# A change to a kernel

A Trainium2 kernel in Tile for eight cores. Each change is traced through the code before it is run; then its result is given, and at the end why.

## The inputs

From the reference program:

~~~python
kernel_name = 'mk_adj_preln_d2_adj_r2_7ee320'
~~~

The reference program's inputs, by name, type and shape, before any split over the cores:

~~~text
x: bfloat16 [8192, 128]
adj: bfloat16 [8192, 8192]
L0_gnn_W: bfloat16 [128, 128]
L0_gnn_b: bfloat16 [128]
L1_gnn_gcn_w: bfloat16 [128, 128]
L1_gnn_gcn_b: bfloat16 [128]
L1_gnn_ln_g: bfloat16 [128]
L1_gnn_ln_b: bfloat16 [128]
L1_gnn_w_in: bfloat16 [128, 512]
L1_gnn_conv_w: bfloat16 [256, 4]
L1_gnn_conv_b: bfloat16 [256]
L1_gnn_w_xp: bfloat16 [256, 40]
L1_gnn_w_dt: bfloat16 [8, 256]
L1_gnn_b_dt: bfloat16 [256]
L1_gnn_A_log: bfloat16 [256, 16]
L1_gnn_D_skip: bfloat16 [256]
L1_gnn_w_out: bfloat16 [256, 128]
~~~

## The kernel

This version passes the check below.

~~~python
from collections import deque
import numpy as np
import concourse.bass as bass
import concourse.tile as tile
from concourse import mybir
from concourse.masks import make_identity
BF = mybir.dt.bfloat16
F32 = mybir.dt.float32
AF = mybir.ActivationFunctionType
ALU = mybir.AluOpType
PSUM = bass.MemoryType.PSUM
def input_shard_spec():
    return {}
def kernel(tc, ins, outs):
    nc = tc.nc
    V, S, G, T = nc.vector, nc.scalar, nc.gpsimd, nc.tensor
    x, adj, out = ins["x"], ins["adj"], outs[0]
    W0, b0 = ins["L0_gnn_W"], ins["L0_gnn_b"]
    gcn_w, gcn_b = ins["L1_gnn_gcn_w"], ins["L1_gnn_gcn_b"]
    ln_g, ln_b = ins["L1_gnn_ln_g"], ins["L1_gnn_ln_b"]
    w_in, conv_w, conv_b = ins["L1_gnn_w_in"], ins["L1_gnn_conv_w"], ins["L1_gnn_conv_b"]
    w_xp, w_dt, b_dt = ins["L1_gnn_w_xp"], ins["L1_gnn_w_dt"], ins["L1_gnn_b_dt"]
    A_log, D_skip, w_out = ins["L1_gnn_A_log"], ins["L1_gnn_D_skip"], ins["L1_gnn_w_out"]
    S.preload_act_table_set("natural_log_exp_and_others")
    pid = nc.sync.partition_id()
    waves = [[0], [1], [2, 3], [4, 5], [6, 7]]
    pairs = [[0, 1], [2, 3], [4, 5], [6, 7]]
    NW = len(waves)
    wof = {b: (w, j) for w, bl in enumerate(waves) for j, b in enumerate(bl)}
    NB = [len(bl) for bl in waves]
    rv = [nc.dram_tensor(f"rv{b}", [4, 16, 8, 128], BF, kind="Internal") for b in range(8)]
    bcr = [nc.dram_tensor(f"bcr{b}", [32, 8, 128], BF, kind="Internal") for b in range(8)]
    oall = [nc.dram_tensor(f"oall{b}", [8, 128, 128], BF, kind="Internal") for b in range(8)]
    mask_c = nc.inline_tensor(np.array([[0.0]] + [[1.0]] * 7, np.float32))
    per = tc.alloc_tile_pool(name="per", bufs=1)
    big = tc.alloc_tile_pool(name="big", bufs=1)
    BB = 64 * 128 * 2
    adjT = [big.tile([128, 64, NB[w] * 128], BF, name=f"adjT{w}", offset=waves[w][0] * BB) for w in range(NW)]
    haloT = per.tile([128, 64, 24], BF, name="haloT")
    h2all = per.tile([128, 8, 1024], BF, name="h2all")
    x1 = per.tile([128, 8, 128], F32, name="x1")
    ident = per.tile([128, 128], BF, name="ident")
    identf = per.tile([128, 128], F32, name="identf")
    yr = [per.tile([128, 2, 128], BF, name=f"yr{b}") for b in range(8)]
    drecv = [y[0:8, :, :].rearrange("p h t -> p (h t)").bitcast(F32) for y in yr]
    epsc = per.tile([128, 2], F32, name="epsc")
    WT = per.tile([128, 128], BF, name="WT")
    gw = per.tile([128, 128], BF, name="gw")
    b0bc = per.tile([128, 128], BF, name="b0bc")
    Wk = per.tile([128, 4, 256], BF, name="Wk")
    wz = per.tile([128, 256], BF, name="wz")
    wbc = per.tile([128, 2, 32], BF, name="wbc")
    wo = per.tile([128, 2, 128], BF, name="wo")
    vec = per.tile([128, 14], F32, name="vec")
    vb = per.tile([128, 9], BF, name="vb")
    Asc = per.tile([128, 4], F32, name="Asc")
    mask = per.tile([128, 1], F32, name="mask")
    selY = per.tile([128, 32], BF, name="selY")
    Cm = per.tile([128, 128], BF, name="Cm")
    J1 = per.tile([128, 128], BF, name="J1")
    dinv_own = per.tile([128, 8], F32, name="dinv_own")
    dinv = per.tile([128, 8, 8], F32, name="dinv")
    rr = per.tile([128, 8], F32, name="rr")
    h3h = per.tile([128, 24], BF, name="h3h")
    W2 = per.tile([128, 2, 256], BF, name="W2")
    mb = per.tile([128, 1], F32, name="mb")
    SO = 7 * BB
    wnat = big.tile([128, 128], BF, name="wnat", offset=SO)
    wxc = big.tile([128, 256], BF, name="wxc", offset=SO + 256)
    cwb = big.tile([128, 1024], BF, name="cwb", offset=SO + 768)
    wxp = big.tile([128, 2, 40], BF, name="wxp", offset=SO + 3072)
    wdt = big.tile([8, 256], BF, name="wdt", offset=SO + 3328)
    wxT = big.tile([8, 2, 128], BF, name="wxT", offset=SO + 3840)
    av = big.tile([128, 4], BF, name="av", offset=SO + 2816)
    ae = big.tile([128, 4], F32, name="ae", offset=SO + 2848)
    gb, gv, bv = vec[:, 0:1], vec[:, 1:2], vec[:, 2:3]
    cb, ncb, zb, nzb, bdt, Dk = vec[:, 3:5], vec[:, 5:7], vec[:, 7:9], vec[:, 9:11], vec[:, 11:13], vb[:, 5:7]
    hp = tc.alloc_tile_pool(name="hp", bufs=1)
    hall = hp.tile([128, 8, 1024], BF, name="hall")
    xo = hp.tile([128, 8, 128], BF, name="xo")
    h0 = hp.tile([128, 8, 128], BF, name="h0")
    shared = [hall[:], h2all[:]] + [y[:] for y in yr]
    shared += [t[:, :, :, :] for t in rv] + [t[:, :, :] for t in bcr] + [t[:, :, :] for t in oall]
    with tc.collective(replica_groups=[list(range(8))], shared_outs=shared, sems=16 + 4 * 8) as cc, tc.manual_schedule():
        sems = list(cc.sems)
        make_identity(nc, ident[:])
        make_identity(nc, identf[:])
        V.memset(epsc[:, 0:1], 1e-5)
        V.memset(epsc[:, 1:2], 1e-9)
        V.memset(J1[:], 1.0 / 128)
        G.tensor_tensor(Cm[:], ident[:], J1[:], op=ALU.subtract)
        idv = ident[:].rearrange("p (g d) -> p g d", g=4)
        G.tensor_add(selY[:], idv[:, 0, :], idv[:, 1, :])
        G.tensor_add(selY[:], selY[:], idv[:, 2, :])
        G.tensor_add(selY[:], selY[:], idv[:, 3, :])
        with tc.tile_pool(name="warm", bufs=1, space=PSUM) as wps:
            wt_ = wps.tile([128, 128], BF, name="wt_")
            for _ in range(40):
                T.transpose(wt_[:], ident[:], ident[:])
        def rstd(dst, src, eps):
            S.activation(dst, src, AF.Ln, bias=epsc[:, 0:1] if eps == 1e-5 else epsc[:, 1:2])
            S.activation(dst, dst, AF.Exp, scale=-0.5)
        lp = tc.alloc_tile_pool(name="ln0", bufs=1)
        xv = x[:, :].rearrange("(b c p) m -> c p b m", c=8, p=128)
        nc.sync.dma_start(out=xo[:], in_=xv[bass.ds(pid, 1)].rearrange("c p b m -> (c p) b m"))
        def layer0_norm():
            st = lp.tile([128, 8, 6], F32, name="st")
            mv = lp.tile([128, 8, 2], F32, name="mv")
            for b in range(8):
                V.bn_stats(out=st[:, b, :], in_=xo[:, b, :])
            for b in range(8):
                V.bn_aggr(out=mv[:, b, :], in_=st[:, b, :])
            for b in range(8):
                V.tensor_scalar(h0[:, b, :], xo[:, b, :], mv[:, b, 0:1], 0.0, op0=ALU.subtract, op1=ALU.max)
            S.activation(rr[:], mv[:, :, 1], AF.Ln, bias=epsc[:, 0:1])
            S.activation(rr[:], rr[:], AF.Copy, scale=-0.5)
        def send_h0(p):
            sl = slice(p * 256, p * 256 + 256)
            sm_ = sems[0] if p == 0 else sems[12 + p]
            inc = cc.remote_dma_broadcast_einops(hall[:, :, sl], h0[:, 2 * p:2 * p + 2, :].rearrange("p b f -> p (b f)"),
                                                 remote_sem=sm_, repeat="R p c -> S p R c")
            cc.wait_inc(sm_, inc, acquire=[hall[:, :, sl]])
        Av = A_log[:, :].rearrange("(h s p) (g i) -> s h g p i", h=2, s=8, g=4)
        small = deque([
            (wnat[:], W0[:, :]),
            (cwb[:], conv_w[:, :].rearrange("c k -> (c k)").unsqueeze(0).to_broadcast([128, 1024])),
            (wxc[:], w_in[:, 0:256]),
            (wxp[:], w_xp[:, :].rearrange("(h p) c -> p h c", h=2)),
            (wdt[:], w_dt[:, :]),
            (vb[:, 2:3], ln_b[:].unsqueeze(1)),
            (wz[:], w_in[:, 256:512]),
            (vb[:, 3:5], conv_b[:].rearrange("(h p) -> p h", h=2)),
            (vb[:, 0:1], gcn_b[:].unsqueeze(1)),
            (vb[:, 1:2], ln_g[:].unsqueeze(1)),
            (vb[:, 7:9], b_dt[:].rearrange("(h p) -> p h", h=2)),
        ] + [(av[g * 32 + h * 16:g * 32 + h * 16 + 16, :], Av[bass.ds(pid, 1), h, g, :, :].rearrange("s p i -> (s p) i"))
             for g in range(4) for h in range(2)] + [
            (mask[:], mask_c[bass.ds(pid, 1), :].to_broadcast([128, 1])),
            (b0bc[:], b0[:].unsqueeze(0).to_broadcast([128, 128])),
            (gw[:], gcn_w[:, :]),
            (vb[:, 5:7], D_skip[:].rearrange("(h p) -> p h", h=2)),
            (wo[:], w_out[:, :].rearrange("(h p) c -> p h c", h=2)),
        ])
        def load_small():
            if small:
                o, i = small.popleft()
                nc.sync.dma_start(out=o, in_=i)
        def setup_compute(ps, ps2):
            T.transpose(ps[:, 0:64].bitcast(BF), wnat[:], ident[:])
            for h in range(2):
                T.transpose(ps2[0:8, h * 64:h * 64 + 64].bitcast(BF), wxp[:, h, 0:8], ident[:])
            V.tensor_copy(WT[:], ps[:, 0:64].bitcast(BF))
            V.tensor_copy(wxT[:].rearrange("p h c -> p (h c)"), ps2[0:8, 0:128].bitcast(BF))
            cwv = cwb[:].rearrange("p (c k) -> p k c", k=4)
            for k in range(4):
                G.tensor_tensor(Wk[:, k, :], wxc[:], cwv[:, k, :], op=ALU.mult)
            for h in range(2):
                for w in range(2):
                    G.tensor_copy(wbc[:, h, :].rearrange("p (g w i) -> p w g i", g=4, w=2)[:, w, :, :],
                                  wxp[:, h, 8 + 16 * w:24 + 16 * w].rearrange("p (g i) -> p g i", g=4))
        def setup_w2(ps, h, j):
            T.matmul(ps[:, 0:128], lhsT=wxT[:, h, :], rhs=wdt[:, j * 128:(j + 1) * 128], start=True, stop=True)
            V.tensor_copy(W2[:, h, j * 128:(j + 1) * 128], ps[:, 0:128])
        def setup_vec():
            G.tensor_copy(vec[:, 0:3], vb[:, 0:3])
            G.tensor_copy(bdt, vb[:, 7:9])
            S.activation(ae[:], av[:], AF.Exp)
            V.tensor_scalar(Asc[:], ae[:], -1.0, 0.0, op0=ALU.mult, op1=ALU.add)
            V.tensor_scalar(mb[:], mask[:], -1.0, bv, op0=ALU.add, op1=ALU.mult)
        def setup_bias(ps):
            lb = vb[:, 2:3]
            for h in range(2):
                for tap in range(4):
                    T.matmul(ps[:, h:h + 1], lhsT=Wk[:, tap, h * 128:(h + 1) * 128], rhs=lb, start=(tap == 0), stop=(tap == 3))
            for h in range(2):
                T.matmul(ps[:, 2 + h:3 + h], lhsT=wz[:, h * 128:(h + 1) * 128], rhs=lb, start=True, stop=True)
            V.tensor_tensor(cb, ps[:, 0:2], vb[:, 3:5], op=ALU.add)
            V.tensor_copy(zb, ps[:, 2:4])
            V.tensor_scalar(ncb, cb, -1.0, 0.0, op0=ALU.mult, op1=ALU.add)
            V.tensor_scalar(nzb, zb, -1.0, 0.0, op0=ALU.mult, op1=ALU.add)
        adv = adj[:, :].rearrange("(b c p) m -> c b p m", c=8, p=128)
        adh = adj[:, :].rearrange("(a q) m -> a q m", q=128)
        acc0 = tc.alloc_tile_pool(name="acc0", bufs=1, space=PSUM)
        a0 = acc0.tile([128, 8, 128], F32, name="a0")
        npool = tc.alloc_tile_pool(name="nat", bufs=5)
        sm = tc.alloc_tile_pool(name="sm", bufs=2)
        tps = tc.alloc_tile_pool(name="tp", bufs=2, space=PSUM)
        dps = tc.alloc_tile_pool(name="dps", bufs=2, space=PSUM)
        def hblk(c, b):
            return hall[:, c, b * 128:(b + 1) * 128]
        def arhs(q, b):
            w, j = wof[b]
            return adjT[w][:, q, j * 128:(j + 1) * 128]
        started = set()
        def mm0(s, p):
            bank = p // 4
            first = bank not in started
            started.add(bank)
            for c in range(8):
                T.matmul(a0[:, p, :], lhsT=hblk(c, s), rhs=arhs(s * 8 + c, p), start=first and c == 0,
                         stop=(s == 7 and c == 7), skip_group_check=True)
        pend = deque()
        def drain(n):
            while pend and n > 0:
                mm0(*pend.popleft())
                n -= 1
        dps_t = {}
        dsums = {}
        def load(b, kc):
            nt = npool.tile([128, 2048], BF, name="nt")
            cs = slice(kc * 2048, kc * 2048 + 2048)
            nc.sync.dma_start(out=nt[:], in_=adv[bass.ds(pid, 1), b, :, cs].rearrange("a p m -> (a p) m"))
            return nt
        hnat = big.tile([24, 8192], BF, name="hnat", offset=6 * BB)
        def load_halo():
            nc.sync.dma_start(out=hnat[0:3, :], in_=adh[bass.ds((pid + 63) % 64, 1), 125:128, :].rearrange("a p m -> (a p) m"))
            nc.sync.dma_start(out=hnat[3:24, :], in_=adh[bass.ds(pid + 7, 7, step=8), 125:128, :])
        jkA = h2all[:, 0:2, :].rearrange("p c f -> p (c f)")
        jkD = h2all[:, 2:4, :].rearrange("p c f -> p (c f)")
        def degree(b, kc, nt):
            if kc == 0:
                dsums[b] = sm.tile([128, 5], F32, name="dp")
            dp = dsums[b]
            if kc == 3:
                V.tensor_scalar(jkD[:, 0:1280], nt[:, 0:1280], 1.0, 0.0, op0=ALU.mult, op1=ALU.add, accum_out=dp[:, 3:4])
                S.activation(jkA[:, 0:768], nt[:, 1280:2048], AF.Copy, accum_out=dp[:, 4:5])
            elif kc == 0:
                fd = h2all[:, 4 + b % 2, :]
                G.tensor_tensor(fd, nt[:, 0:1024], nt[:, 1024:2048], op=ALU.add)
            else:
                S.activation(jkA, nt[:], AF.Copy, accum_out=dp[:, kc:kc + 1])
            if kc == 1:
                S.activation(jkA[:, 0:1024], h2all[:, 4 + b % 2, :], AF.Copy, accum_out=dp[:, 0:1])
        pts = {}
        def transp(b, kc, nt):
            pt = tps.tile([128, 16, 128], BF, name="pt")
            pts[b, kc] = pt
            rows = 128 if b < 8 else 24
            for c in range(16):
                o = c * 128 + (kc * 2048 if b == 8 else 0)
                T.transpose(pt[:, c, 0:rows], nt[0:rows, o:o + 128], ident[0:rows, 0:rows])
        def evac(b, kc):
            pt = pts.pop((b, kc))
            qs = slice(kc * 16, kc * 16 + 16)
            if b < 8:
                w, j = wof[b]
                V.tensor_copy(adjT[w][:, qs, j * 128:(j + 1) * 128], pt[:])
            else:
                V.tensor_copy(haloT[:, qs, :], pt[:, :, 0:24])
        def sum_d(b):
            dsum = sm.tile([128, 1], F32, name="dsum")
            V.tensor_reduce(out=dsum[:], in_=dsums[b][:], op=ALU.add, axis=mybir.AxisListType.X)
            S.activation(dsum[:], dsum[:], AF.Ln, bias=epsc[:, 1:2])
            rss[b] = sm.tile([128, 1], F32, name="rs")
            S.activation(rss[b][:], dsum[:], AF.Exp, scale=-0.5, bias=rr[:, b:b + 1])
            S.activation(dinv_own[:, b:b + 1], dsum[:], AF.Exp, scale=-0.5)
        rss = {}
        def send_d(b):
            dr = dps.tile([128, 136], F32, name="dr")
            dps_t[b] = dr
            T.matmul(dr[0:1, 0:128], lhsT=rss[b][:], rhs=identf[:], start=True, stop=True)
            dsend = sm.tile([1, 128], F32, name="dsend")
            V.tensor_copy(dsend[:], dr[0:1, 0:128])
            inc = cc.remote_dma_broadcast_einops(drecv[b], dsend[:], remote_sem=sems[1 + b],
                                                 repeat="R p c -> S (R p) c")
            cc.wait_inc(sems[1 + b], inc, acquire=[drecv[b]])
        def recv_d(b):
            dr = dps_t[b]
            T.transpose(dr[:, 128:136], drecv[b], identf[0:8, 0:8])
            V.tensor_copy(dinv[:, b, :], dr[:, 128:136])
            if b == 7:
                for c in range(8):
                    V.tensor_scalar(hblk(c, b), hblk(c, b), dinv[:, b, c:c + 1], 0.0, op0=ALU.mult, op1=ALU.add)
            else:
                hb = hall[:, :, b * 128:(b + 1) * 128]
                G.tensor_tensor(hb, hb, dinv[:, b, :].unsqueeze(2).to_broadcast([128, 8, 128]), op=ALU.mult)
        known, loaded = [], []
        def know(b):
            known.append(b)
            for p in loaded:
                pend.append((b, p))
        def have(b):
            loaded.append(b)
            for k in known:
                pend.append((k, b))
        nts = {}
        order = [(b, kc) for b in range(8) for kc in range(4)]
        nload = 0
        def load_upto(n):
            nonlocal nload
            while nload < min(n, 32):
                nts[order[nload]] = load(*order[nload])
                nload += 1
        load_upto(4)
        layer0_norm()
        send_h0(0)
        load_halo()
        for t, (b, kc) in enumerate(order):
            load_upto(t + 1)
            nt = nts.pop((b, kc))
            degree(b, kc, nt)
            if kc == 3:
                sum_d(b)
            transp(b, kc, nt)
            if kc == 0 and b > 0:
                send_d(b - 1)
            drain(1 + (t % 2 if t < 28 else 1))
            evac(b, kc)
            if kc == 2 and b > 0:
                recv_d(b - 1)
            if kc == 3:
                have(b)
                if b > 0:
                    know(b - 1)
            if kc == 2 and b in (0, 2, 4):
                send_h0(b // 2 + 1)
            load_upto(t + 5)
            load_small()
            if t == 3:
                for k2 in range(4):
                    transp(8, k2, hnat)
                    evac(8, k2)
            if (b, kc) == (2, 3):
                setup_compute(dps.tile([128, 136], F32, name="dr"), dps.tile([128, 136], F32, name="dr"))
            if 12 <= t < 16:
                setup_w2(dps.tile([128, 136], F32, name="dr"), (t - 12) // 2, t % 2)
            if (b, kc) == (4, 2):
                setup_bias(dps.tile([128, 136], F32, name="dr"))
            if (b, kc) == (5, 2):
                setup_vec()
        while small:
            load_small()
        rest = sorted(pend, key=lambda sp: sp[1] // 4)
        pend.clear()
        pend.extend(rest)
        drain(1)
        send_d(7)
        drain(8)
        recv_d(7)
        drain(len([1 for sp in pend if sp[1] < 4]))
        st = lp.tile([128, 8, 6], F32, name="st1")
        mv = lp.tile([128, 8, 2], F32, name="mv1")
        h2 = h0
        for hf in range(2):
            drain(100 if hf else 0)
            for p in range(4 * hf, 4 * hf + 4):
                mm0(7, p)
            s0 = sm.tile([128, 4, 128], BF, name="s0")
            S.activation(s0[:], a0[:, 4 * hf:4 * hf + 4, :], AF.Copy)
            if hf == 0:
                s0a = s0
        for hf, s0 in ((0, s0a), (1, s0)):
            po = tps.tile([128, 4, 128], F32, name="po", tag="pt")
            for i in range(4):
                T.matmul(po[:, i, :], lhsT=s0[:, i, :], rhs=WT[:], start=True, stop=True)
            for i in range(4):
                b = hf * 4 + i
                tmp = sm.tile([128, 128], F32, name="tmp")
                V.scalar_tensor_tensor(tmp[:], po[:, i, :], dinv_own[:, b:b + 1], b0bc[:], op0=ALU.mult, op1=ALU.add)
                V.scalar_tensor_tensor(x1[:, b, :], tmp[:], 0.0, xo[:, b, :], op0=ALU.max, op1=ALU.add)
                V.bn_stats(out=st[:, b, :], in_=x1[:, b, :])
                V.bn_aggr(out=mv[:, b, :], in_=st[:, b, :])
                if i % 2 == 1:
                    pr = slice(b - 1, b + 1)
                    rstd(mv[:, pr, 1], mv[:, pr, 1], 1e-5)
                    for c in (b - 1, b):
                        V.tensor_scalar(h2[:, c, :], x1[:, c, :], mv[:, c, 0:1], 0.0, op0=ALU.subtract, op1=ALU.max)
                        S.activation(h2[:, c, :], h2[:, c, :], AF.Copy, scale=mv[:, c, 1:2])
                    p = b // 2
                    sl = slice(p * 256, p * 256 + 256)
                    inc = cc.remote_dma_broadcast_einops(h2all[:, :, sl], h2[:, b - 1:b + 1, :].rearrange("p b f -> p (b f)"),
                                                         remote_sem=sems[9 + p], repeat="R p c -> S p R c")
                    cc.wait_inc(sems[9 + p], inc, acquire=[h2all[:, :, sl]])
        for pool in (dps, tps, sm, npool, acc0, lp, hp):
            pool.release()
        fr = tc.alloc_tile_pool(name="fr", bufs=1)
        keep = tc.alloc_tile_pool(name="keep", bufs=1)
        sc = tc.alloc_tile_pool(name="sc", bufs=2)
        ps = tc.alloc_tile_pool(name="ps1", bufs=1, space=PSUM)
        uD, sz = {}, {}
        def front(w):
            bl, nb_ = waves[w], NB[w]
            n = nb_ * 128
            m = n + 24 if w == 0 else n
            a1 = ps.tile([128, 256], F32, name="a1")
            if w == 0:
                a1h = ps.tile([128, 256], F32, name="a1h", tag="H", bufs=2)
            for q in range(64):
                b, c = q // 8, q % 8
                T.matmul(a1[:, 0:n], lhsT=h2all[:, c, b * 128:(b + 1) * 128], rhs=adjT[w][:, q, :],
                         start=(q == 0), stop=(q == 63))
                if w == 0:
                    T.matmul(a1h[:, 0:24], lhsT=h2all[:, c, b * 128:(b + 1) * 128], rhs=haloT[:, q, :],
                             start=(q == 0), stop=(q == 63))
                if w >= 2 and q % 16 == 15 and q < 63:
                    yield
            yield
            s1 = fr.tile([128, 256], BF, name="s1")
            S.activation(s1[:, 0:n], a1[:, 0:n], AF.Copy)
            if w == 0:
                S.activation(s1[:, n:m], a1h[:, 0:24], AF.Copy)
            hps = ps.tile([128, 256], F32, name="hps", tag="H", bufs=2)
            T.matmul(hps[:, 0:m], lhsT=gw[:], rhs=s1[:, 0:m], start=True, stop=True)
            hr = fr.tile([128, 256], BF, name="hr")
            S.activation(hr[:, 0:m], hps[:, 0:m], AF.Relu, bias=gb)
            cen = ps.tile([128, 256], F32, name="cen", tag="H", bufs=2)
            T.matmul(cen[:, 0:m], lhsT=Cm[:], rhs=hr[:, 0:m], start=True, stop=True)
            sq = fr.tile([128, 256], BF, name="sq")
            S.activation(sq[:, 0:m], cen[:, 0:m], AF.Square)
            var = ps.tile([128, 256], F32, name="var", tag="H", bufs=2)
            T.matmul(var[:, 0:m], lhsT=J1[:], rhs=sq[:, 0:m], start=True, stop=True)
            rs = fr.tile([128, 256], F32, name="rs")
            rstd(rs[:, 0:m], var[:, 0:m], 1e-5)
            yield
            h3 = fr.tile([128, 2, 131], BF, name="h3")
            V.scalar_tensor_tensor(h3[:, 0:nb_, 3:131], cen[:, 0:n].rearrange("p (j t) -> p j t", t=128), gv,
                                   rs[:, 0:n].rearrange("p (j t) -> p j t", t=128), op0=ALU.mult, op1=ALU.mult)
            if w == 0:
                V.scalar_tensor_tensor(h3h[:], cen[:, n:m], gv, rs[:, n:m], op0=ALU.mult, op1=ALU.mult)
                V.tensor_scalar(h3h[:, 0:3], h3h[:, 0:3], mask[:, 0:1], mb[:, 0:1], op0=ALU.mult, op1=ALU.add)
            V.tensor_copy(h3[:, 0:nb_, 0:3], h3h[:, bl[0] * 3:bl[0] * 3 + nb_ * 3].rearrange("p (j r) -> p j r", r=3))
            xc = ps.tile([128, 2, 2, 128], F32, name="xc")
            zp = ps.tile([128, 2, 2, 128], F32, name="zp")
            for h in range(2):
                for j in range(nb_):
                    for tap in range(4):
                        T.matmul(xc[:, h, j, :], lhsT=Wk[:, tap, h * 128:(h + 1) * 128], rhs=h3[:, j, tap:tap + 128],
                                 start=(tap == 0), stop=(tap == 3))
            e1 = fr.tile([128, 2, 2, 128], F32, name="e1")
            e1v = e1[:, :, 0:nb_, :]
            for h in range(2):
                S.activation(e1[:, h, 0:nb_, :], xc[:, h, 0:nb_, :], AF.Exp, scale=-1.0, bias=ncb[:, h:h + 1])
            S.activation(e1v, e1v, AF.Ln, bias=1.0)
            S.activation(e1v, e1v, AF.Exp, scale=-1.0)
            for h in range(2):
                T.matmul(zp[:, h, 0:nb_, :], lhsT=wz[:, h * 128:(h + 1) * 128], rhs=h3[:, 0:nb_, 3:131], start=True, stop=True)
            yield
            u = fr.tile([128, 2, 2, 128], BF, name="u")
            for h in range(2):
                V.scalar_tensor_tensor(u[:, h, 0:nb_, :], xc[:, h, 0:nb_, :], cb[:, h:h + 1], e1[:, h, 0:nb_, :],
                                       op0=ALU.add, op1=ALU.mult)
            dtp = ps.tile([128, 2, 256], F32, name="dtp", tag="D")
            for j in range(2):
                for h in range(2):
                    T.matmul(dtp[:, j, 0:n], lhsT=W2[:, h, j * 128:(j + 1) * 128], rhs=u[:, h, 0:nb_, :], start=(h == 0), stop=(h == 1))
            dbc = ps.tile([32, 256], F32, name="dbc", tag="H", bufs=2)
            for h in range(2):
                T.matmul(dbc[:, 0:n], lhsT=wbc[:, h, :], rhs=u[:, h, 0:nb_, :], start=(h == 0), stop=(h == 1))
            ab = fr.tile([128, 2, 256], F32, name="ab")
            rl = fr.tile([128, 2, 256], F32, name="rl", tag="e1")
            for h in range(2):
                S.activation(ab[:, h, 0:n], dtp[:, h, 0:n], AF.Abs, bias=bdt[:, h:h + 1])
            S.activation(ab[:, :, 0:n], ab[:, :, 0:n], AF.Exp, scale=-1.0)
            S.activation(ab[:, :, 0:n], ab[:, :, 0:n], AF.Ln, bias=1.0)
            bcs = fr.tile([32, 2, 128], BF, name="bcs")
            S.activation(bcs[:, 0:nb_, :], dbc[:, 0:n].rearrange("p (j t) -> p j t", t=128), AF.Copy)
            for j, b in enumerate(bl):
                sm_ = sems[17 + 4 * b]
                inc = cc.remote_dma_broadcast_einops(bcr[b][:, :, :], bcs[:, j, :], remote_sem=sm_, repeat="R p t -> S p R t")
                cc.wait_inc(sm_, inc, acquire=[bcr[b][:, :, :]])
            yield
            for h in range(2):
                V.tensor_scalar(rl[:, h, 0:n], dtp[:, h, 0:n], bdt[:, h:h + 1], 0.0, op0=ALU.add, op1=ALU.max)
            dtw = fr.tile([128, 4, 2, 128], BF, name="dtw")
            V.tensor_tensor(dtw[:, 0:2, 0:nb_, :], ab[:, :, 0:n].rearrange("p h (j t) -> p h j t", t=128),
                            rl[:, :, 0:n].rearrange("p h (j t) -> p h j t", t=128), op=ALU.add)
            V.tensor_tensor(dtw[:, 2:4, 0:nb_, :], dtw[:, 0:2, 0:nb_, :], u[:, :, 0:nb_, :], op=ALU.mult)
            for j, b in enumerate(bl):
                sm_ = sems[16 + 4 * b]
                inc = cc.remote_dma_broadcast_einops(rv[b][:, :, :, :], dtw[:, :, j, :], remote_sem=sm_,
                                                     rearrange="R (S p) q t -> S q p R t", sizes=dict(p=16))
                cc.wait_inc(sm_, inc, acquire=[rv[b][:, :, :, :]])
            e2 = fr.tile([128, 2, 2, 128], F32, name="e2", tag="e1")
            e2v = e2[:, :, 0:nb_, :]
            for h in range(2):
                S.activation(e2[:, h, 0:nb_, :], zp[:, h, 0:nb_, :], AF.Exp, scale=-1.0, bias=nzb[:, h:h + 1])
            S.activation(e2v, e2v, AF.Ln, bias=1.0)
            S.activation(e2v, e2v, AF.Exp, scale=-1.0)
            yield
            uD[w] = keep.tile([128, 2, nb_, 128], BF, name=f"uD{w}")
            sz[w] = keep.tile([128, 2, nb_, 128], BF, name=f"sz{w}")
            for h in range(2):
                V.scalar_tensor_tensor(sz[w][:, h, :, :], zp[:, h, 0:nb_, :], zb[:, h:h + 1], e2[:, h, 0:nb_, :],
                                       op0=ALU.add, op1=ALU.mult)
            for h in range(2):
                G.tensor_tensor(uD[w][:, h, :, :], u[:, h, 0:nb_, :], Dk[:, h:h + 1].unsqueeze(2).to_broadcast([128, nb_, 128]), op=ALU.mult)
            yield
        hst, blk, ats, hcs, bbs, yps, ysbs, ops, obs = {}, {}, {}, {}, {}, {}, {}, {}, {}
        def scan_load(b):
            rvv = rv[b][:, :, :, :].rearrange("(x h) p r t -> (h p) x (r t)", x=2)
            bcv = bcr[b][:, :, :].rearrange("(g w i) r t -> g w i (r t)", w=2, g=4)
            dwt = sc.tile([128, 2, 1024], BF, name="dwt")
            BC = big.tile([128, 2, 4, 1024], BF, name=f"BC{b}", offset=(b % 2) * 2 * BB)
            for g in range(4):
                nc.sync.dma_start(out=dwt[g * 32:g * 32 + 32, :, :], in_=rvv)
            for wq in range(2):
                for g in range(4):
                    nc.sync.dma_start(out=BC[g * 32:g * 32 + 32, wq, :, :],
                                      in_=bcv[g, wq].unsqueeze(0).to_broadcast([32, 4, 1024]))
            blk[b] = (dwt, BC)
        def step_exp(n):
            b, i = n // 4, n % 4
            ats[n] = big.tile([128, 1024], F32, name=f"a{n}", offset=BB + (n % 3) * 4096)
            S.activation(ats[n][:], blk[b][0][:, 0, :], AF.Exp, scale=Asc[:, i:i + 1])
        def on_pool(n):
            return n % 2 == 1 and n >= 4
        def step_bb(n):
            b, i = n // 4, n % 4
            if on_pool(n):
                bbs[n] = big.tile([128, 1024], BF, name=f"bb{n}", offset=BB + 12288 + (n // 2 % 2) * 2048)
            else:
                bbs[n] = sc.tile([128, 1024], BF, name="bb", bufs=1)
            (G if on_pool(n) else V).tensor_tensor(bbs[n][:], blk[b][0][:, 1, :], blk[b][1][:, 0, i, :], op=ALU.mult)
        def step_scan(n):
            b, i = n // 4, n % 4
            if b % 2 == 0:
                h_ = sc.tile([128, 1024], BF, name=f"h{i}", bufs=1)
            else:
                h_ = big.tile([128, 1024], BF, name=f"hb{n}", offset=3 * BB + i * 2048)
            init = 0.0 if b == 0 else hst[n - 4][:, 1023:1024]
            V.tensor_tensor_scan(h_[:], ats[n][:], bbs[n][:], init, op0=ALU.mult, op1=ALU.add)
            hst[n] = h_
        def step_hc(n):
            b, i = n // 4, n % 4
            hcs[n] = sc.tile([128, 1024], BF, name="hc", bufs=3)
            G.tensor_tensor(hcs[n][:], hst[n][:], blk[b][1][:, 1, i, :], op=ALU.mult)
        def step_y(n):
            b, i = n // 4, n % 4
            if i == 0:
                yps[b] = ps.tile([32, 2, 512], F32, name="yp")
            for q in range(2):
                T.matmul(yps[b][:, q, :], lhsT=selY[:], rhs=hcs[n][:, q * 512:(q + 1) * 512], start=(i == 0), stop=(i == 3))
        def y_out(b):
            ysb = big.tile([32, 8, 128], BF, name=f"ysb{b}", offset=3 * BB + 8192 + (b % 2) * 2048)
            S.activation(ysb[:].rearrange("p r t -> p (r t)"), yps[b][:].rearrange("p q t -> p (q t)"), AF.Copy)
            sm_ = sems[18 + 4 * b]
            inc = cc.remote_dma_broadcast_einops(yr[b][:], ysb[:], remote_sem=sm_,
                                                 rearrange="R (h p) S t -> S (R p) h t", sizes=dict(h=2))
            cc.wait_inc(sm_, inc, acquire=[yr[b][:]])
        def tail_a(b):
            w, j = wof[b]
            gt = fr.tile([128, 2, 128], BF, name="gt")
            V.tensor_tensor(gt[:], yr[b][:], uD[w][:, :, j, :], op=ALU.add)
            V.tensor_tensor(gt[:], gt[:], sz[w][:, :, j, :], op=ALU.mult)
            ops[b] = ps.tile([128, 128], F32, name="op", tag="H", bufs=2)
            for h in range(2):
                T.matmul(ops[b][:], lhsT=gt[:, h, :], rhs=wo[:, h, :], start=(h == 0), stop=(h == 1))
        def tail_b(b):
            ob = fr.tile([128, 128], BF, name="ob")
            V.tensor_tensor(ob[:], ops[b][:], x1[:, b, :], op=ALU.add)
            sm_ = sems[19 + 4 * b]
            inc = cc.remote_dma_broadcast_einops(oall[b][:, :, :], ob[:], remote_sem=sm_, repeat="R p f -> S R p f")
            cc.wait_inc(sm_, inc, acquire=[oall[b][:, :, :]])
        def store(b):
            nc.sync.dma_start(out=out[b * 1024:(b + 1) * 1024, :].rearrange("(p r) f -> p (r f)", p=128),
                              in_=oall[b][:, :, :].rearrange("r p c -> (r p c)").rearrange("(q z) -> q z", q=128))
        fronts = [front(w) for w in range(NW)]
        def stages(*ws):
            for w in ws:
                next(fronts[w], None)
        stages(0, 0, 0, 0)
        stages(1)
        stages(0)
        scan_load(0)
        stages(0)
        stages(1)
        stages(2, 2)
        step_exp(0)
        step_exp(1)
        stages(1)
        todo = deque([(1, 2), (1, 2), (1, 2), (2,), (2,), (2,), (2, 3)] + [(3,)] * 7 + [(3, 4)] + [(4,)] * 8)
        for n in range(36):
            b, i = n // 4, n % 4
            if n < 32:
                if n >= 2:
                    step_y(n - 2)
                if i == 0 and b >= 2:
                    tail_a(b - 2)
                if i == 1 and b >= 2:
                    tail_b(b - 2)
                if n + 2 < 32:
                    step_exp(n + 2)
                if n >= 1:
                    step_hc(n - 1)
                if n + 2 < 32 and on_pool(n + 2):
                    step_bb(n + 2)
                if not on_pool(n):
                    step_bb(n)
                step_scan(n)
                if todo:
                    stages(*todo.popleft())
                if i == 1 and b >= 1:
                    y_out(b - 1)
                if i == 1 and b < 7:
                    scan_load(b + 1)
                if i == 3 and b >= 2:
                    store(b - 2)
        step_hc(31)
        step_y(30)
        step_y(31)
        y_out(7)
        tail_a(6)
        tail_b(6)
        tail_a(7)
        tail_b(7)
        store(6)
        store(7)
        for pool in (ps, sc, keep, fr):
            pool.release()
    big.release()
    per.release()
~~~

## The check

Each version is built for the chip and then run in the instruction-level simulator with its race detector on. The run must end, and the outputs must be finite and agree with the reference within bounds. A version can fail by a data race, a semaphore race, a deadlock, NaN or inf, wrong values, a read of memory that it has not written, or a refusal by the build. The simulator fills memory that was never written with NaN and refuses most reads of bytes that still belong to an earlier tile. Tile gives a tile its slot at its first write; tiles of one tag take their slots in the order in which the code first writes them, while other ready work may be reordered; a deadlock over slots is found when the kernel is built.

## Change 1, to the kernel above

~~~diff
--- before.py
+++ after.py
@@ -145,15 +145,17 @@
             if small:
                 o, i = small.popleft()
                 nc.sync.dma_start(out=o, in_=i)
-        def setup_compute(ps, ps2):
+        def setup_wt(ps):
             T.transpose(ps[:, 0:64].bitcast(BF), wnat[:], ident[:])
+            V.tensor_copy(WT[:], ps[:, 0:64].bitcast(BF))
+        def setup_compute(ps2):
             for h in range(2):
                 T.transpose(ps2[0:8, h * 64:h * 64 + 64].bitcast(BF), wxp[:, h, 0:8], ident[:])
-            V.tensor_copy(WT[:], ps[:, 0:64].bitcast(BF))
             V.tensor_copy(wxT[:].rearrange("p h c -> p (h c)"), ps2[0:8, 0:128].bitcast(BF))
+        def setup_wk(k):
             cwv = cwb[:].rearrange("p (c k) -> p k c", k=4)
-            for k in range(4):
-                G.tensor_tensor(Wk[:, k, :], wxc[:], cwv[:, k, :], op=ALU.mult)
+            G.tensor_tensor(Wk[:, k, :], wxc[:], cwv[:, k, :], op=ALU.mult)
+        def setup_wbc():
             for h in range(2):
                 for w in range(2):
                     G.tensor_copy(wbc[:, h, :].rearrange("p (g w i) -> p w g i", g=4, w=2)[:, w, :, :],
@@ -162,8 +164,8 @@
             T.matmul(ps[:, 0:128], lhsT=wxT[:, h, :], rhs=wdt[:, j * 128:(j + 1) * 128], start=True, stop=True)
             V.tensor_copy(W2[:, h, j * 128:(j + 1) * 128], ps[:, 0:128])
         def setup_vec():
-            G.tensor_copy(vec[:, 0:3], vb[:, 0:3])
-            G.tensor_copy(bdt, vb[:, 7:9])
+            V.tensor_copy(vec[:, 0:3], vb[:, 0:3])
+            V.tensor_copy(bdt, vb[:, 7:9])
             S.activation(ae[:], av[:], AF.Exp)
             V.tensor_scalar(Asc[:], ae[:], -1.0, 0.0, op0=ALU.mult, op1=ALU.add)
             V.tensor_scalar(mb[:], mask[:], -1.0, bv, op0=ALU.add, op1=ALU.mult)
@@ -181,11 +183,14 @@
         adv = adj[:, :].rearrange("(b c p) m -> c b p m", c=8, p=128)
         adh = adj[:, :].rearrange("(a q) m -> a q m", q=128)
         acc0 = tc.alloc_tile_pool(name="acc0", bufs=1, space=PSUM)
-        a0 = acc0.tile([128, 8, 128], F32, name="a0")
+        a0A = acc0.tile([128, 4, 128], F32, name="a0A")
+        a0B = acc0.tile([128, 2, 128], F32, name="a0B")
+        a0C = acc0.tile([128, 2, 128], F32, name="a0C")
+        a0 = [a0A[:, 0:2, :], a0A[:, 2:4, :], a0B[:], a0C[:]]
         npool = tc.alloc_tile_pool(name="nat", bufs=5)
         sm = tc.alloc_tile_pool(name="sm", bufs=2)
         tps = tc.alloc_tile_pool(name="tp", bufs=2, space=PSUM)
-        dps = tc.alloc_tile_pool(name="dps", bufs=2, space=PSUM)
+        dps = tc.alloc_tile_pool(name="dps", bufs=1, space=PSUM)
         def hblk(c, b):
             return hall[:, c, b * 128:(b + 1) * 128]
         def arhs(q, b):
@@ -193,18 +198,17 @@
             return adjT[w][:, q, j * 128:(j + 1) * 128]
         started = set()
         def mm0(s, p):
-            bank = p // 4
+            bank = (0, 0, 0, 0, 1, 1, 2, 2)[p]
             first = bank not in started
             started.add(bank)
             for c in range(8):
-                T.matmul(a0[:, p, :], lhsT=hblk(c, s), rhs=arhs(s * 8 + c, p), start=first and c == 0,
+                T.matmul(a0[p // 2][:, p % 2, :], lhsT=hblk(c, s), rhs=arhs(s * 8 + c, p), start=first and c == 0,
                          stop=(s == 7 and c == 7), skip_group_check=True)
         pend = deque()
         def drain(n):
             while pend and n > 0:
                 mm0(*pend.popleft())
                 n -= 1
-        dps_t = {}
         dsums = {}
         def load(b, kc):
             nt = npool.tile([128, 2048], BF, name="nt")
@@ -257,7 +261,6 @@
         rss = {}
         def send_d(b):
             dr = dps.tile([128, 136], F32, name="dr")
-            dps_t[b] = dr
             T.matmul(dr[0:1, 0:128], lhsT=rss[b][:], rhs=identf[:], start=True, stop=True)
             dsend = sm.tile([1, 128], F32, name="dsend")
             V.tensor_copy(dsend[:], dr[0:1, 0:128])
@@ -265,7 +268,7 @@
                                                  repeat="R p c -> S (R p) c")
             cc.wait_inc(sems[1 + b], inc, acquire=[drecv[b]])
         def recv_d(b):
-            dr = dps_t[b]
+            dr = dps.tile([128, 136], F32, name="dr")
             T.transpose(dr[:, 128:136], drecv[b], identf[0:8, 0:8])
             V.tensor_copy(dinv[:, b, :], dr[:, 128:136])
             if b == 7:
@@ -316,67 +319,80 @@
                 send_h0(b // 2 + 1)
             load_upto(t + 5)
             load_small()
-            if t == 3:
-                for k2 in range(4):
-                    transp(8, k2, hnat)
-                    evac(8, k2)
-            if (b, kc) == (2, 3):
-                setup_compute(dps.tile([128, 136], F32, name="dr"), dps.tile([128, 136], F32, name="dr"))
-            if 12 <= t < 16:
-                setup_w2(dps.tile([128, 136], F32, name="dr"), (t - 12) // 2, t % 2)
-            if (b, kc) == (4, 2):
+            if 4 <= t < 8:
+                transp(8, t - 4, hnat)
+                evac(8, t - 4)
+            if t == 9:
+                setup_compute(dps.tile([128, 136], F32, name="dr"))
+            if t == 10:
+                setup_wt(dps.tile([128, 136], F32, name="dr"))
+            if t in (9, 13):
+                setup_wk(t // 4 * 2 - 4)
+                setup_wk(t // 4 * 2 - 3)
+            if t == 17:
+                setup_wbc()
+            if t >= 12 and kc == 1 and t < 28:
+                setup_w2(dps.tile([128, 136], F32, name="dr"), (b - 3) // 2, (b - 3) % 2)
+            if t == 18:
                 setup_bias(dps.tile([128, 136], F32, name="dr"))
-            if (b, kc) == (5, 2):
+            if t == 29:
                 setup_vec()
         while small:
             load_small()
-        rest = sorted(pend, key=lambda sp: sp[1] // 4)
+        rest = sorted(pend, key=lambda sp: sp[1])
         pend.clear()
         pend.extend(rest)
         drain(1)
         send_d(7)
         drain(8)
         recv_d(7)
-        drain(len([1 for sp in pend if sp[1] < 4]))
         st = lp.tile([128, 8, 6], F32, name="st1")
         mv = lp.tile([128, 8, 2], F32, name="mv1")
         h2 = h0
-        for hf in range(2):
-            drain(100 if hf else 0)
-            for p in range(4 * hf, 4 * hf + 4):
-                mm0(7, p)
-            s0 = sm.tile([128, 4, 128], BF, name="s0")
-            S.activation(s0[:], a0[:, 4 * hf:4 * hf + 4, :], AF.Copy)
-            if hf == 0:
-                s0a = s0
-        for hf, s0 in ((0, s0a), (1, s0)):
-            po = tps.tile([128, 4, 128], F32, name="po", tag="pt")
-            for i in range(4):
+        def epi_copy(p):
+            s0 = sm.tile([128, 2, 128], BF, name="s0")
+            S.activation(s0[:], a0[p], AF.Copy)
+            return s0
+        def epi(p, s0):
+            bs = (2 * p, 2 * p + 1)
+            po = tps.tile([128, 2, 128], F32, name="po", tag="pt")
+            for i in range(2):
                 T.matmul(po[:, i, :], lhsT=s0[:, i, :], rhs=WT[:], start=True, stop=True)
-            for i in range(4):
-                b = hf * 4 + i
-                tmp = sm.tile([128, 128], F32, name="tmp")
-                V.scalar_tensor_tensor(tmp[:], po[:, i, :], dinv_own[:, b:b + 1], b0bc[:], op0=ALU.mult, op1=ALU.add)
-                V.scalar_tensor_tensor(x1[:, b, :], tmp[:], 0.0, xo[:, b, :], op0=ALU.max, op1=ALU.add)
+            tmp = sm.tile([128, 2, 128], F32, name="tmp")
+            for i, b in enumerate(bs):
+                V.scalar_tensor_tensor(tmp[:, i, :], po[:, i, :], dinv_own[:, b:b + 1], b0bc[:], op0=ALU.mult, op1=ALU.add)
+            for i, b in enumerate(bs):
+                V.scalar_tensor_tensor(x1[:, b, :], tmp[:, i, :], 0.0, xo[:, b, :], op0=ALU.max, op1=ALU.add)
+            for b in bs:
                 V.bn_stats(out=st[:, b, :], in_=x1[:, b, :])
+            for b in bs:
                 V.bn_aggr(out=mv[:, b, :], in_=st[:, b, :])
-                if i % 2 == 1:
-                    pr = slice(b - 1, b + 1)
-                    rstd(mv[:, pr, 1], mv[:, pr, 1], 1e-5)
-                    for c in (b - 1, b):
-                        V.tensor_scalar(h2[:, c, :], x1[:, c, :], mv[:, c, 0:1], 0.0, op0=ALU.subtract, op1=ALU.max)
-                        S.activation(h2[:, c, :], h2[:, c, :], AF.Copy, scale=mv[:, c, 1:2])
-                    p = b // 2
-                    sl = slice(p * 256, p * 256 + 256)
-                    inc = cc.remote_dma_broadcast_einops(h2all[:, :, sl], h2[:, b - 1:b + 1, :].rearrange("p b f -> p (b f)"),
-                                                         remote_sem=sems[9 + p], repeat="R p c -> S p R c")
-                    cc.wait_inc(sems[9 + p], inc, acquire=[h2all[:, :, sl]])
+            pr = slice(2 * p, 2 * p + 2)
+            rstd(mv[:, pr, 1], mv[:, pr, 1], 1e-5)
+            for b in bs:
+                V.tensor_scalar(h2[:, b, :], x1[:, b, :], mv[:, b, 0:1], 0.0, op0=ALU.subtract, op1=ALU.max)
+            for b in bs:
+                S.activation(h2[:, b, :], h2[:, b, :], AF.Copy, scale=mv[:, b, 1:2])
+            sl = slice(p * 256, p * 256 + 256)
+            inc = cc.remote_dma_broadcast_einops(h2all[:, :, sl], h2[:, pr, :].rearrange("p b f -> p (b f)"),
+                                                 remote_sem=sems[9 + p], repeat="R p c -> S p R c")
+            cc.wait_inc(sems[9 + p], inc, acquire=[h2all[:, :, sl]])
+        prev = None
+        for p in range(4):
+            drain(len([1 for sp in pend if sp[1] < 2 * p + 2]))
+            mm0(7, 2 * p)
+            mm0(7, 2 * p + 1)
+            cur = epi_copy(p)
+            if prev is not None:
+                epi(p - 1, prev)
+            prev = cur
+        epi(3, prev)
         for pool in (dps, tps, sm, npool, acc0, lp, hp):
             pool.release()
-        fr = tc.alloc_tile_pool(name="fr", bufs=1)
-        keep = tc.alloc_tile_pool(name="keep", bufs=1)
-        sc = tc.alloc_tile_pool(name="sc", bufs=2)
-        ps = tc.alloc_tile_pool(name="ps1", bufs=1, space=PSUM)
+        fr = tc.alloc_tile_pool(name="fr", bufs=1, reuse_waits="tile")
+        keep = tc.alloc_tile_pool(name="keep", bufs=1, reuse_waits="tile")
+        sc = tc.alloc_tile_pool(name="sc", bufs=2, reuse_waits="tile")
+        ps = tc.alloc_tile_pool(name="ps1", bufs=1, space=PSUM, reuse_waits="tile")
         uD, sz = {}, {}
         def front(w):
             bl, nb_ = waves[w], NB[w]
~~~

### Trace

1. Hunks in order.
 - `setup_compute` splits into `setup_wt`, `setup_compute`, `setup_wk`, `setup_wbc`.
 - `setup_vec` moves two copies from Pool to Vector.
 - `a0` becomes three PSUM tiles. `dps` goes to one buffer, and `mm0` gets a new bank map.
 - `send_d` and `recv_d` each take their own `dr`.
 - The halo transposes move to t=4..7. The setup calls move to t=9, 10, 13, 17, 18, 21, 25 and 29.
 - The epilogue runs per pair of blocks, with `s0` and `tmp` of two blocks each.
 - Four pools gain `reuse_waits="tile"`.

2. PSUM space. `a0A` is 4*128*4 = 2048 bytes, one bank. `a0B` and `a0C` are 1024 bytes each, padded to a bank each. `pt` is 16*128*2 = 4096 bytes, two banks, twice: four. `dr` is one. The sum is 3+4+1 = 8 banks, which is exactly what exists. `wps` closed earlier by its `with`.

3. Accumulation bits. Per the Trainium skill's PSUM page, a `first_mm` matmul clears the bits of the whole bank on the quadrants written. The map `(0, 0, 0, 0, 1, 1, 2, 2)[p]` gives one start per tile, on the first matmul issued there. Later groups in the bank use disjoint columns, find clear bits and overwrite. That is the allowed idiom. `a0[p // 2][:, p % 2, :]` for p=3 is `a0A[:, 2:4, :]` at index 1, so column block 3; for p=6 it is `a0C` at 0. All are correct.

4. Does pair 0's copy collide with pair 1's matmuls in `a0A`? `epi_copy(0)` reads `a0A` on Scalar, and the next `mm0` calls write the same bank from the PE. Both go through one tile, and Tile serialises two engines on one bank of a tensor. No start flag is raised again, so the partial sums of p=2,3 survive.

5. The pending list. It is sorted by `sp[1]`. Trip p=0 drains the entries below 2, then issues `mm0(7, 0)` and `mm0(7, 1)`; p=3 drains all entries below 8. The nine entries drained earlier come off the front and the count is taken on what remains. Every (s,p) pair is issued once, and `recv_d(7)` has scaled block 7 before any `mm0(7, ...)`.

6. `dr` with one buffer. At t=8 `send_d(1)` writes it and copies it out; at t=10 `recv_d(1)` takes it, then `setup_wt` takes it. Each use is a PE write followed by a Vector copy with nothing held across uses, so one slot does not block by itself.

7. Small loads. Entry t is issued at step t: `wnat` 0, `cwb` 1, `wxc` 2, `wxp` 3, `wdt` 4, `vb[:, 2:3]` 5, `wz` 6, `vb[:, 3:5]` 7, `vb[:, 7:9]` 10, `av` 11 to 18, `mask` 19. `setup_wk` at t=9 gives k = 9//4*2-4 = 0 and 1; t=13 gives 2 and 3. `setup_w2` runs at t=13, 17, 21, 25 as (0,0), (0,1), (1,0), (1,1). `setup_bias` at t=18 finds `Wk`, `wz` and `vb` in place. All inputs precede their readers. The Vector copies of `vb` into `vec` are legal SBUF copies.

8. Do the setup tiles still live when their bytes are taken? They lie at `SO = 7 * BB`, in the `big` pool. `adjT[4]` has offset 6*BB and is [128, 64, 256] bf16 = 32768 bytes, so it covers 6*BB to 8*BB, all of `wnat`, `wxc`, `cwb`, `wxp`, `wdt`, `wxT`, `av` and `ae`. Its first write is `evac(6, 0)` at t=24. Before the change the last user was `setup_vec` at (5,2), t=22, so every setup tile was finished. Now `setup_w2(1,1)` reads `wxT` and `wdt` at t=25, and `setup_vec` reads `av` and first writes `ae` at t=29.

9. The t=25 use first. `evac(6, 0)` on Vector must wait until `wxT` and `wdt` are let go, that is for the PE matmul at t=25. Before it the PE has `transp(6, 1)`, whose `pt` slot was freed by `evac(5, 3)`, and the drain of ready products. `dr` was emptied by `send_d(5)`'s copy, ahead of `evac(6, 0)` on Vector. The PE can therefore reach that matmul, and this alone is only a delay.

10. The t=29 use. `adjT[4]` waits for `av`, whose last reader is `S.activation(ae[:], av[:], AF.Exp)` at t=29. Scalar executes in order, and ahead of it stands `sum_d(6)` at t=27, whose `Ln` needs `V.tensor_reduce` of block 6. That reduce is queued on Vector behind `evac(6, 0)`. So Vector's evac waits for Scalar's t=29 instruction, and Scalar waits for Vector's reduce behind the evac.

11. A second cycle sits on the same line. `ae` is first written after `adjT[4]`, inside its bytes, so its slot needs `adjT[4]` released. `adjT[4]` is read until `front(4)`, far later, and its own first write waits for `av`, which that same activation must release. `tc.manual_schedule()` leaves no evident room to hoist the activation before t=24.

12. Could byte-level overlap excuse it? `av` at SO+2816 is 5*512+256, so it falls in the j=1 half of row q=37, written only by `evac(7, 2)` at t=30, after t=29. `wdt` is likewise touched first at t=26. If fixed-offset tiles were ordered only by touched bytes, no datum would be lost. But a tile takes its whole slot at its first write, so the stated rule is tile-level. The printed lines do not show how `offset=` is handled beyond that.

13. Remaining places. The halo transposes at t=4..7 read `hnat`, loaded before the loop, and finish before t=24. `s0` halves and `tmp` doubles, so `sm` does not grow. `h2` reuses `h0` after its sends. The body of `reuse_waits="tile"` is not printed; it names tile-level waits on pool reuse, and nothing printed contradicts the order.

14. Weighing. Arithmetic, banks and inputs hold. The one serious finding is `setup_vec` at t=29 against `adjT[4]`'s first write at t=24: a slot cycle through `av` and `ae`, on every schedule that keeps program order. The forecast is a deadlock, found at build. The doubt is whether overlapping offsets are tracked by bytes, in which case the version would pass.

Verdict before the run: it deadlocks (chance of passing: 27 in 100).

### Result

The version deadlocked.

~~~text
concourse.bass_interp.DeadlockException: Deadlock detected!
Tile adjT4_108 (needed by I-1211, InstTensorCopy from kernel.py::251) is waiting for a slot of tag 'offset=98304 bytes=32768 bufs=1 align_bytes=32' of pool 'big' (bufs=1); live tiles on the bytes of that tag's free slots: av_149.
Tile pt_1256 (needed by I-1257, InstMatmult from kernel.py::245) is waiting for a slot of tag 'pt' (without tag= or offset=, a tile's tag is its name) of pool 'tp' (bufs=2); all of that tag's slots are held by pt_1180, pt_1216.
Tile nt_1330 (needed by I-1331, InstDMACopy from kernel.py::216) is waiting for a slot of tag 'nt' (without tag= or offset=, a tile's tag is its name) of pool 'nat' (bufs=5); all of that tag's slots are held by nt_1130, nt_1175, nt_1212, nt_1250, nt_1286.
If the tiles on a line above must be live at the same time, raise bufs= for their tag or give some of them another tag.
If tiles on the same bytes must be live at the same time, give one of them other bytes, for example with offset= or a larger ring window.
Core 0, ins I-1249, InstTensorCopy from kernel.py::251 deadlocked waiting for instruction I-1211, InstTensorCopy from kernel.py::251 to start in instruction I-1249
Core 0, ins I-1254, InstTensorCopy from kernel.py::165 deadlocked waiting for instruction I-1249, InstTensorCopy from kernel.py::251 to start in instruction I-1254
Core 0, ins I-1258, InstMatmult from kernel.py::245 deadlocked waiting for instruction I-1257, InstMatmult from kernel.py::245 to start in instruction I-1258
Core 0, ins I-1259, InstMatmult from kernel.py::245 deadlocked waiting for instruction I-1258, InstMatmult from kernel.py::245 to start in instruction I-1259
Core 0, ins I-1261, InstMatmult from kernel.py::245 deadlocked waiting for instruction I-1258, InstMatmult from /opt
~~~

## Trying a fix

Step 10 found it: I-1211 is `evac(6, 0)`, offset 98304 is 6*16384, and `av_149` is held for `setup_vec` at t=29. `setup_vec` must precede t=24 and follow `mask`, loaded at t=19; t=22 is its proven place. Only `av_149` is named, so `setup_w2(1, 1)` can stay.

~~~diff
--- before.py
+++ after.py
@@ -336,5 +336,5 @@
             if t == 18:
                 setup_bias(dps.tile([128, 136], F32, name="dr"))
-            if t == 29:
+            if t == 22:
                 setup_vec()
         while small:
~~~

At t=22 `av` has its last reader and `ae` its write and read before `adjT[4]` is first written, so neither can hold those bytes; all eight `av` loads and `mask` are already issued. The matmul at t=25 only delays the evacuation. What the deadlock may have hidden is the copy of `a0A[:, 0:2, :]` while the groups of p=2 and 3 are open, and the effect of `reuse_waits="tile"`. Both look sound. Chance of passing: 85 in 100.

The patched version passed the check.

The run confirms that `setup_vec` at t=22 clears the cycle, and the order at t=25 passes; it was not run on a chip. The patch cures the fault, giving up only the later place of `setup_vec`; no hunk is proven alone. "`setup_vec` must precede t=24" holds only while `av` and `ae` stay in those bytes. Placing both outside `adjT[4]`, as in `per`, is another place to mend.

## Why change 1 failed

The rule that decides the case, from the message and the settled behaviour of tiles placed by offset: overlapping tiles keep their first writes in program order, and each waits for the last use of the tiles written earlier on its bytes.

Before the change `setup_vec` stood at `(5, 2)`. The last reader of `av`, and the write and read of `ae`, therefore came before the first write of `adjT[4]`.

On a chip. The build stops while the instructions are being ordered, so no program exists and nothing reaches a chip.

The trace in hindsight. Steps 8 and 10 decided it: the byte range against `av`, then Vector and Scalar waiting on each other. Step 9's claim that the t=25 use "is only a delay" is borne out by the patched version, which keeps that use and passes.

Step 1 is false in "The setup calls move to" for t=18: `setup_bias` stood at `(4, 2)`, which is 4\*4+2 = 18 already.

Step 12's open doubt is settled: `av`'s own bytes are written only from t=30, yet the t=24 copy was held, so the wait is for the whole tile. Step 11 guessed that there was no room to hoist; I-1249 waiting on I-1211 agrees with it for Vector. Its second cycle, through `ae`, follows from the same rule but was not run separately; the patched version lacks it, since `ae` is written and read at t=22.

To carry over. When a setup step moves later, find the first write of any larger tile sharing its bytes through `offset=`, and look for the readers of every small tile there that the code places after it. Such a reader only delays that write if it can run without it, as `setup_w2(1, 1)` at t=25 does; it closes a cycle if it waits, by data or, where `tc.manual_schedule()` fixes the order of the engines, through any engine's queue, for something behind that write, as `setup_vec` at t=29 does. A small tile first written after the larger one must wait for the larger one's last use.
